# Three-layer pairwise feature-interaction network with MLP head over 39 gathered embeddings

A Trainium2 kernel in raw Bass, and a series of changes to it. Each change is traced through the code, then its result is given.

GpSimd gathers the rows of 39 tables, and the PE transposes them and sums 7 shifted pair products per group into `cur0`, which is split into two float32r parts. Each of the 128 tiles then runs 10 chunks of matmuls (four features each, three in the last) into six PSUM banks of `Y`, used as a ring of three two-bank units. ScalarE multiplies units 0, 2 and 4 by the features in place, while VectorE takes units 1 and 3 with fused multiply-adds into `sum_a` and `sum_b` and reduces everything into `cur1` in 21 steps counted by `acc_steps`. `chunk` waits for the step that `FREED` names before it writes a bank again, and later matmuls form the next layer and the MLP. All engines are ordered by explicit semaphores, and a tail after the loop reuses the banks of `Y`.

## The inputs

The reference program's inputs, by name, type and shape:

~~~text
dense_ctx: float32 [1024, 16]
ids: int32 [1024, 39]
tbl_0: float32 [12500, 16]
tbl_1: float32 [125000, 16]
tbl_2: float32 [125000, 16]
tbl_3: float32 [1250, 16]
tbl_4: float32 [1250, 16]
tbl_5: float32 [1250, 16]
tbl_6: float32 [1250, 16]
tbl_7: float32 [1250, 16]
tbl_8: float32 [12500, 16]
tbl_9: float32 [125000, 16]
tbl_10: float32 [12500, 16]
tbl_11: float32 [12500, 16]
tbl_12: float32 [1250, 16]
tbl_13: float32 [1000, 16]
tbl_14: float32 [1250, 16]
tbl_15: float32 [12500, 16]
tbl_16: float32 [12500, 16]
tbl_17: float32 [125000, 16]
tbl_18: float32 [125000, 16]
tbl_19: float32 [125000, 16]
tbl_20: float32 [1000, 16]
tbl_21: float32 [1000, 16]
tbl_22: float32 [125000, 16]
tbl_23: float32 [1250, 16]
tbl_24: float32 [125000, 16]
tbl_25: float32 [1000, 16]
tbl_26: float32 [12500, 16]
tbl_27: float32 [125000, 16]
tbl_28: float32 [125000, 16]
tbl_29: float32 [125000, 16]
tbl_30: float32 [125000, 16]
tbl_31: float32 [1250, 16]
tbl_32: float32 [1250, 16]
tbl_33: float32 [1250, 16]
tbl_34: float32 [1000, 16]
tbl_35: float32 [1250, 16]
tbl_36: float32 [1250, 16]
tbl_37: float32 [125000, 16]
tbl_38: float32 [125000, 16]
W_top1: float32 [400, 512]
b_top1: float32 [512]
W_top2: float32 [512, 256]
b_top2: float32 [256]
W_top3: float32 [256, 1]
L0_rec_f0: float32 [1521, 128]
L0_rec_f1: float32 [4992, 128]
L0_rec_f2: float32 [4992, 128]
~~~

## The kernel

This version passes the check below.

~~~python
from contextlib import ExitStack
import concourse.bass as bass
from concourse import mybir
F32 = mybir.dt.float32
F32R = mybir.dt.float32r
I32 = mybir.dt.int32
ALU = mybir.AluOpType
ACT = mybir.ActivationFunctionType
AX = mybir.AxisListType
P = 128
B, NF, D = 1024, 39, 16
M = 128
BT = B // P
QG = 4
GB = P // QG
GN = GB * D
JT = GN // P
TB = P // D
TPB = QG * JT
NG = QG * BT
NT = TPB * BT
FC = NF + 1
SHIFTS = NF // 2 + 1
BLK = P // NF
K0 = -(-SHIFTS // BLK)
K0_ROWS = [NF * sum(k + K0 * j < SHIFTS for j in range(BLK)) for k in range(K0)]
SEL = BLK * NF
SEQ = SEL + K0 - 1
ROW_PARTS = [(0, NF), (NF, NF), (2 * NF, NF), (SEL, SEQ - SEL)]
RING = 3
CH = 10
CH_F = [range(4 * c, min(4 * c + 4, NF)) for c in range(CH)]
UNITS = CH // 2
UB = 3
SCALED_UNITS = (0, 2, 4)
SCALED = tuple(c for c in range(CH) if c // 2 in SCALED_UNITS)
NSC = len(SCALED)
SUM_SLOT = 3
R0, FUSE2, FUSE3, R1, JOIN, FUSE6, FUSE7, MERGE, R2 = 1, 2, 6, 10, 11, 12, 16, 20, 21
NST = 21
FREED = {0: R0, 1: R0, 2: FUSE2 + 3, 3: FUSE3 + 3, 4: R1, 5: R1, 6: FUSE6 + 3, 7: FUSE7 + 3, 8: R2, 9: R2}
SLOTS = JT * CH
AT_SUM = [12 + 3 * k for k in range(K0)]
AT_G = 5
AT_X = 2
AT_SCALARS = SLOTS - 1
L2_PARTS = 3
L2_F = NF // L2_PARTS
L2_SLICES = [range(0, 4), range(4, 7), range(7, 10), range(10, 13)]
EARLY = 16
FIRST_EARLY = 4
AHEAD = 10
def small_bank_uses():
    uses = [("scalars", 0), ("scalars", 1)]
    for g in range(NG):
        bt, q = divmod(g, QG)
        for j in range(JT):
            if q == 2 and bt + 1 < BT:
                uses.append(("x", bt + 1, j))
            if g or j:
                uses.append(("G", JT * g + j - 1))
            if j == JT - 1 and g + 2 < NG:
                uses.append(("scalars", g + 2))
    uses.append(("G", NT - 1))
    return {u: n for n, u in enumerate(uses)}
def sum_bank_uses():
    uses = [("sum", 0)]
    for g in range(NG):
        bt, q = divmod(g, QG)
        if q and bt:
            uses.append(("l2", bt - 1, q - 1))
        m = mlp_in_group(g)
        if m is not None:
            uses += [("mlp", m, i) for i in range(3)]
        if g + 1 < NG:
            uses.append(("sum", g + 1))
    uses.append(("l2", BT - 1, 0))
    return {u: n for n, u in enumerate(uses)}
def mlp_in_group(g):
    bt, q = divmod(g, QG)
    if q == 0 and bt >= 2:
        return bt - 2
    return BT - 2 if g == NG - 1 else None
def mlp_tile(g):
    return 0 if g % QG == 0 else 1
S_USE = small_bank_uses()
C_USE = sum_bank_uses()
X_BEFORE = {u: sum(v[0] == "x" and S_USE[v] < n for v in S_USE) for u, n in S_USE.items()}
S_BEFORE = {u: n - X_BEFORE[u] for u, n in S_USE.items()}
def gathers_in_tile(t):
    if t < TPB - AHEAD:
        n, tiles = NF - EARLY, TPB - AHEAD
        return 1, range(EARLY + n * t // tiles, EARLY + n * (t + 1) // tiles)
    step, u = divmod(t + AHEAD, TPB)
    u, tiles = u - 2, TPB - 2
    if step + 1 >= BT or u < 0:
        return None
    return step + 1, range(NF * u // tiles, NF * (u + 1) // tiles)
def build(nc, dense, ids, tables, w1, b1, w2, b2, w3, f0, f1, f2, out):
    ctx = ExitStack()
    with ctx:
        def sb(name, shape, dt=F32):
            return ctx.enter_context(nc.sbuf_tensor(name, shape, dt))
        def ps(name, cols=512):
            return ctx.enter_context(nc.psum_tensor(name, [P, cols], F32))
        def sem(name):
            return ctx.enter_context(nc.semaphore(name))
        f1_high = sb("f1_high", [P, NF, M], F32R)
        f1_low = sb("f1_low", [P, NF, M], F32R)
        f2_sb = sb("f2_sb", [P, NF, M])
        f0_sum = sb("f0_sum", [SEL, K0, M])
        w1_sb = sb("w1_sb", [P, 3, 512])
        w1_dense = sb("w1_dense", [D, 512])
        w2_sb = sb("w2_sb", [P, 4, 256])
        w3_sb = sb("w3_sb", [P, 2])
        b1_sb = sb("b1_sb", [P, 4])
        b2_sb = sb("b2_sb", [P, 2])
        ident = sb("ident", [P, P])
        block = sb("block", [P, TB])
        ids_sb = sb("ids_sb", [P, BT, NF], I32)
        rows = sb("rows", [P, NF * D])
        rows_seq = sb("rows_seq", [P, D, SEQ])
        x_seq = sb("x_seq", [SEQ, 2, P, D])
        base = sb("base", [SEL, 2, GN])
        shifted = sb("shifted", [SEL, K0 - 1, GN])
        pairs = sb("pairs", [SEL, RING, GN])
        cur0_high = sb("cur0_high", [P, 2, GN], F32R)
        cur0_low = sb("cur0_low", [P, 2, GN], F32R)
        x_col = sb("x_col", [P, QG, JT, FC])
        sum_a = sb("sum_a", [P, 2, M])
        sum_b = sb("sum_b", [P, 2, M])
        part = sb("part", [P, 2, M])
        cur1 = sb("cur1", [P, 2, M])
        x_block = sb("x_block", [P, 2, JT, TB * FC])
        G = sb("G", [P, 2 * FC * P])
        f1_raw = G[:, 0:NF * M]
        f0_mirror = G[0:SEL, FC * P:FC * P + K0 * M].rearrange("p (k m) -> p k m", m=M)
        dense_sb = G[:, FC * P + K0 * M:FC * P + K0 * M + BT * D].rearrange("p (t c) -> p t c", t=BT)
        z0, z2 = sb("z0", [P, 3 * P]), sb("z2", [P, P])
        z_dense = sb("z_dense", [D, B])
        h1 = sb("h1", [P, 4, P])
        h2 = sb("h2", [P, 2, P])
        y = sb("y", [1, B])
        Y = ps("Y", 2 * UB * 512)
        S = ps("S")
        C = ps("C")
        ids_in = sem("ids_in")
        gathered = sem("gathered")
        consts_made, block_ready, ones_set = sem("consts_made"), sem("block_ready"), sem("ones_set")
        mirror_zero, f0_in, f0_ready = sem("mirror_zero"), sem("f0_in"), sem("f0_ready")
        f1_in, f1_high_ready, f1_ready = [sem(f"f1_in{i}") for i in range(3)], sem("f1_high_ready"), sem("f1_ready")
        f2_in, dense_in, mlp_in = sem("f2_in"), sem("dense_in"), sem("mlp_in")
        dense_filled, dense_read = sem("dense_filled"), sem("dense_read")
        first_filled, first_read, rest_read = sem("first_filled"), sem("first_read"), sem("rest_read")
        first_rows, rows_taken, x_read = sem("first_rows"), sem("rows_taken"), sem("x_read")
        based = [sem("based_even"), sem("based_odd")]
        copied = [sem(f"copied{k}") for k in range(1, K0)]
        pool_copied = sem("pool_copied")
        first_pairs, pairs_ready = sem("first_pairs"), sem("pairs_ready")
        cur0_summed, cur0_high_ready, cur0_ready = sem("cur0_summed"), sem("cur0_high_ready"), sem("cur0_ready")
        c_read = sem("c_read")
        y_filled, scaled, acc_steps = sem("y_filled"), sem("scaled"), sem("acc_steps")
        s_filled, s_read, block_made = sem("s_filled"), sem("s_read"), sem("block_made")
        l2_filled = sem("l2_filled")
        m1_filled, m2_filled, m3_filled, y_ready = sem("m1_filled"), sem("m2_filled"), sem("m3_filled"), sem("y_ready")
        t1_filled, t1_read, t2_filled, t2_read, t3_filled = (
            sem("t1_filled"), sem("t1_read"), sem("t2_filled"), sem("t2_read"), sem("t3_filled"))
        y_out = sem("y_out")
        f1_cuts = [13, 26, 39]
        def f0_pieces():
            for k in range(K0):
                for p0 in range(0, K0_ROWS[k], NF):
                    a = [(f - K0 * (p0 // NF)) % NF for f in range(NF)]
                    b = [(f + k) % NF for f in range(NF)]
                    for mirror in (False, True)[:1 + (b != a)]:
                        src = [NF * v + u if mirror else NF * u + v for u, v in zip(a, b)]
                        cuts = [0] + [f for f in range(1, NF) if src[f] - src[f - 1] != NF + 1] + [NF]
                        for lo, hi in zip(cuts, cuts[1:]):
                            yield mirror, k, p0 + lo, hi - lo, src[lo], NF + 1
        pieces = list(f0_pieces())
        def load_f0(eng, mirrored):
            for mirror, k, p0, n, first, step in pieces:
                if mirror == mirrored:
                    dst = (f0_mirror if mirror else f0_sum)[p0:p0 + n, k, :]
                    eng.dma_start(dst, f0[first:first + step * (n - 1) + 1:step, :]).then_inc(f0_in, 16)
        def bank(t, c):
            b = 2 * ((UNITS * t + c // 2) % UB) + c % 2
            return Y[:, 512 * b:512 * (b + 1)]
        def unit(t, u):
            b = 2 * ((UNITS * t + u) % UB)
            return Y[:, 512 * b:512 * (b + 2)].rearrange("p (s m) -> p m s", m=M)
        def x_cols(bt, q):
            return x_seq[:, bt % 2, :, :].rearrange("p b d -> p (b d)")[:, GN * q:GN * (q + 1)]
        def g_half(bt):
            return G[:, (bt % 2) * (FC * P):(bt % 2 + 1) * (FC * P)].rearrange("p (f b) -> p f b", b=P)
        by_dim = rows[:].rearrange("p (f d) -> p d f", d=D)
        def row_part(lo, n):
            return rows_seq[:, :, lo:lo + n], by_dim[:, :, 0:n]
        def base_copy(eng, g, j):
            off = -K0 * j % NF
            eng.dma_start(base[j * NF:(j + 1) * NF, g % 2, :], x_cols(*divmod(g, QG))[off:off + NF, :])\
               .then_inc(based[g % 2], 16)
        POOL_COPIES = (5, 6)
        def shift_copy(eng, g, k):
            done = pool_copied if g == 0 and k in POOL_COPIES else copied[k - 1]
            cols = x_cols(*divmod(g, QG))
            r = K0_ROWS[k]
            eng.dma_start(shifted[0:r, k - 1, :], cols[k:k + r, :]).then_inc(done, 16)
        blk = ctx.enter_context(nc.Block())
        @blk.sync
        def _(sp):
            sp.dma_start(ids_sb[:], ids.rearrange("(t p) f -> p t f", p=P)).then_inc(ids_in, 16)
            load_f0(sp, False)
            sp.wait_ge(first_read, 4)
            for j in (0, 1):
                base_copy(sp, 0, j)
            for k in (2, 4):
                shift_copy(sp, 0, k)
            for g in range(1, NG):
                bt, q = divmod(g, QG)
                if bt == 0:
                    sp.wait_ge(rest_read, 4)
                elif q == 0:
                    sp.wait_ge(x_read, JT * bt)
                if g >= 3:
                    sp.wait_ge(pairs_ready, K0 * (g - 2))
                elif g == 2:
                    sp.wait_ge(first_pairs, K0)
                for j in range(BLK):
                    base_copy(sp, g, j)
                for k in range(1, K0):
                    if g >= 2:
                        sp.wait_ge(pairs_ready, K0 * (g - 2) + k + 1)
                    else:
                        sp.wait_ge(first_pairs, k + 1)
                    shift_copy(sp, g, k)
                if g == 1:
                    sp.dma_start(f2_sb[:], f2.rearrange("(f g) m -> g f m", g=M)).then_inc(f2_in, 16)
                    sp.dma_start(w1_sb[:], w1[0:3 * P, :].rearrange("(k p) n -> p k n", p=P)).then_inc(mlp_in, 16)
                    sp.dma_start(w1_dense[:], w1[3 * P:3 * P + D, :]).then_inc(mlp_in, 16)
                    sp.dma_start(w2_sb[:], w2.rearrange("(k p) n -> p k n", p=P)).then_inc(mlp_in, 16)
                    sp.dma_start(b1_sb[:], b1.rearrange("(m p) -> p m", p=P),
                                 allow_slow_non_contiguous=True).then_inc(mlp_in, 16)
                    sp.dma_start(b2_sb[:], b2.rearrange("(m p) -> p m", p=P),
                                 allow_slow_non_contiguous=True).then_inc(mlp_in, 16)
                    sp.dma_start(w3_sb[:], w3.rearrange("(k p) o -> p (k o)", p=P),
                                 allow_slow_non_contiguous=True).then_inc(mlp_in, 16)
            sp.wait_ge(c_read, C_USE["mlp", BT - 2, 2] + 1)
            sp.dma_start(out[0:B - P, :].rearrange("b o -> o b"), y[:, 0:B - P]).then_inc(y_out, 16)
            sp.wait_ge(y_ready, 1)
            sp.dma_start(out[B - P:B, :].rearrange("b o -> o b"), y[:, B - P:B]).then_inc(y_out, 16)
            sp.wait_ge(y_out, 32)
        @blk.gpsimd
        def _(pool):
            pool.memset(ident[:], 0.0).then_inc(consts_made, 1)
            pool.memset(block[:], 1.0).then_inc(consts_made, 1)
            pool.wait_ge(consts_made, 2)
            pool.affine_select(out=ident[:], in_=ident[:], compare_op=ALU.not_equal, fill=1.0, base=0,
                               pattern=[[-1, P]], channel_multiplier=1).then_inc(consts_made, 1)
            pool.affine_select(out=block[:], in_=block[:], compare_op=ALU.is_ge, fill=0.0, base=0,
                               pattern=[[-D, TB]], channel_multiplier=1).then_inc(block_ready, 1)
            pool.wait_ge(block_ready, 1)
            pool.affine_select(out=block[:], in_=block[:], compare_op=ALU.is_ge, fill=0.0, base=D - 1,
                               pattern=[[D, TB]], channel_multiplier=-1).then_inc(block_ready, 1)
            def gather(bt, fs):
                for f in fs:
                    pool.indirect_dma_start(
                        out=rows[:, f * D:(f + 1) * D], out_offset=None, in_=tables[f],
                        in_offset=bass.IndirectOffsetOnAxis(ap=ids_sb[:, bt, f:f + 1], axis=0),
                    ).then_inc(gathered, 16)
            def take_rows(bt, j):
                if j == 0:
                    pool.wait_ge(gathered, 16 * NF * (bt + 1))
                    if bt > 1:
                        pool.wait_ge(s_filled, S_USE["x", bt - 1, JT - 1] + 1)
                    else:
                        pool.wait_ge(first_filled, 4)
                lo, n = ROW_PARTS[j]
                pool.tensor_copy(*row_part(lo, n)).then_inc(rows_taken, 1)
            def spread(g):
                bt, q = divmod(g, QG)
                pool.wait_ge(s_read, S_BEFORE["scalars", g] + 1)
                if g >= 2:
                    pool.wait_ge(s_filled, S_USE["G", JT * (g - 1) - 1] + 1)
                for j in range(JT):
                    ins = pool.tensor_tensor(
                        x_block[:, q % 2, j, :].rearrange("p (b f) -> p b f", b=TB),
                        x_col[:, q, j, :].unsqueeze(1).broadcast_to([P, TB, FC]),
                        block[:].unsqueeze(2).broadcast_to([P, TB, FC]), ALU.mult)
                ins.then_inc(block_made, 1)
            def pair(g, k):
                z = K0 * g + k
                r = K0_ROWS[k]
                pool.wait_ge(cur0_summed, z - RING + 1)
                if k == 0:
                    pool.wait_ge(based[g % 2], 16 * BLK * (g // 2 + 1))
                    shift = x_cols(*divmod(g, QG))[0:r, :]
                else:
                    pool.wait_ge(copied[k - 1], 16 * (g if k in POOL_COPIES else g + 1))
                    shift = shifted[0:r, k - 1, :]
                pool.tensor_tensor(pairs[0:r, z % RING, :], shift, base[0:r, g % 2, :], ALU.mult)\
                    .then_inc(pairs_ready, 1)
            pool.wait_ge(ids_in, 16)
            gather(0, range(NF))
            pool.wait_ge(gathered, 16 * NF)
            pool.tensor_copy(*row_part(2 * NF, NF)).then_inc(first_rows, 1)
            pool.wait_ge(first_rows, 4)
            gather(1, range(FIRST_EARLY))
            pool.wait_ge(first_read, 4)
            for k in POOL_COPIES:
                shift_copy(pool, 0, k)
            gather(1, range(FIRST_EARLY, EARLY))
            pool.wait_ge(ones_set, 1)
            pool.wait_ge(block_ready, 2)
            spread(0)
            for g in range(NG):
                bt, q = divmod(g, QG)
                for j in range(JT):
                    t = JT * g + j
                    now = gathers_in_tile(t)
                    fs = list(now[1]) if now else []
                    if now and now[0] > 1 and now[1][0] == 0:
                        pool.wait_ge(rows_taken, len(ROW_PARTS) * (now[0] - 1))
                    if q == 1 and j >= 2 and bt + 1 < BT:
                        for part in ((0, 1), (2, 3))[j - 2]:
                            take_rows(bt + 1, part)
                    ks = ((0, 1, 2), (3, 4), (5, 6), ())[j] if g + 1 < NG else ()
                    for i in range(max(len(ks), len(fs))):
                        if i < len(ks):
                            pair(g + 1, ks[i])
                        if i < len(fs):
                            gather(now[0], fs[i:i + 1])
                    if j == JT - 1 and g + 1 < NG:
                        spread(g + 1)
        @blk.scalar
        def _(act):
            lo = 0
            for i, hi in enumerate(f1_cuts):
                act.dma_start(f1_raw[:, lo * M:hi * M].rearrange("p (f m) -> p f m", m=M),
                              f1.rearrange("(f g) m -> g f m", g=M)[:, lo:hi, :]).then_inc(f1_in[i], 16)
                lo = hi
            act.dma_start(dense_sb, dense.rearrange("(t p) c -> p t c", p=P)).then_inc(dense_in, 16)
            lo = 0
            for i, hi in enumerate(f1_cuts):
                act.wait_ge(f1_in[i], 16)
                act.activation(f1_high[:, lo:hi, :].rearrange("p f m -> p (f m)"), f1_raw[:, lo * M:hi * M],
                               ACT.Copy).then_inc(f1_high_ready, 1)
                lo = hi
            load_f0(act, True)
            for h in range(2):
                act.wait_ge(dense_filled, h + 1)
                act.activation(z_dense[:, h * 512:(h + 1) * 512], Y[0:D, (4 + h) * 512:(5 + h) * 512],
                               ACT.Copy).then_inc(dense_read, 1)
            act.wait_ge(gathered, 16 * NF)
            act.activation(*row_part(0, NF), ACT.Copy).then_inc(first_rows, 1)
            for i in (0, 2):
                act.wait_ge(first_filled, i + 1)
                act.activation(x_seq[:, 0, 0:GB, 4 * i:4 * i + 4],
                               Y[0:SEQ, 512 * i:512 * (i + 1)].rearrange("p (d b) -> p b d", d=4)[:, 0:GB, :],
                               ACT.Copy).then_inc(first_read, 1)
            act.wait_ge(first_read, 4)
            base_copy(act, 0, 2)
            for k in (1, 3):
                shift_copy(act, 0, k)
            for i in range(4):
                act.activation(x_seq[:, 0, GB:P, 4 * i:4 * i + 4],
                               Y[0:SEQ, 512 * i:512 * (i + 1)].rearrange("p (d b) -> p b d", d=4)[:, GB:P, :],
                               ACT.Copy).then_inc(rest_read, 1)
            def read_transposes(bt, i):
                act.wait_ge(s_filled, S_USE["x", bt, i] + 1)
                act.activation(x_seq[:, bt % 2, :, 4 * i:4 * i + 4],
                               S[0:SEQ, :].rearrange("p (d b) -> p b d", d=4), ACT.Copy).then_inc(x_read, 1)
            def read_scalars(g):
                act.wait_ge(s_filled, S_USE["scalars", g] + 1)
                act.activation(x_col[:, g % QG, :, 0:NF],
                               S[:, 0:JT * 2 * NF].rearrange("p (j f) -> p j f", j=JT)[:, :, 0:NF],
                               ACT.Copy).then_inc(s_read, 1)
            def split_cur0(g):
                act.wait_ge(cur0_summed, K0 * (g + 1))
                act.activation(cur0_high[:, g % 2, :], C[:], ACT.Copy).then_inc(cur0_high_ready, 1)
            def read_g(t):
                act.wait_ge(s_filled, S_USE["G", t] + 1)
                b0 = TB * (t % TPB)
                act.activation(g_half(t // TPB)[:, :, b0:b0 + TB],
                               S[:, 0:TB * FC].rearrange("p (b f) -> p f b", b=TB),
                               ACT.Copy).then_inc(s_read, 1)
            def scale_chunk(t, c):
                act.wait_ge(y_filled, CH * t + c + 1)
                where = bank(t, c)
                for i, f in enumerate(CH_F[c]):
                    ins = act.activation(where[:, i * M:(i + 1) * M], where[:, i * M:(i + 1) * M], ACT.Copy,
                                         scale=x_col[:, t // JT % QG, t % JT, f:f + 1])
                ins.then_inc(scaled, 1)
            def relu1(bt, n):
                act.wait_ge(m1_filled, n)
                for m in range(4):
                    ins = act.activation(h1[:, m, :], C[:, m * P:(m + 1) * P], ACT.Relu, bias=b1_sb[:, m:m + 1])
                ins.then_inc(c_read, 1)
            def relu2(bt, n):
                act.wait_ge(m2_filled, n)
                for m in range(2):
                    ins = act.activation(h2[:, m, :], C[:, m * P:(m + 1) * P], ACT.Relu, bias=b2_sb[:, m:m + 1])
                ins.then_inc(c_read, 1)
            def read_y(bt, n):
                act.wait_ge(m3_filled, n)
                act.activation(y[:, bt * P:(bt + 1) * P], C[0:1, 0:P], ACT.Copy).then_inc(c_read, 1)
            read_scalars(0)
            read_scalars(1)
            split_cur0(0)
            for g in range(NG):
                bt, q = divmod(g, QG)
                mlp = mlp_in_group(g)
                if mlp == 0:
                    act.wait_ge(mlp_in, 96)
                for j in range(JT):
                    t = JT * g + j
                    with_mlp = mlp is not None and j == mlp_tile(g)
                    for c in range(CH):
                        if c in SCALED:
                            scale_chunk(t, c)
                        if c == 1:
                            if q == 2 and bt + 1 < BT:
                                read_transposes(bt + 1, j)
                            if j == JT - 1 and g + 1 < NG:
                                split_cur0(g + 1)
                            if with_mlp:
                                relu1(mlp, mlp + 1)
                        if c == AT_G:
                            if t:
                                read_g(t - 1)
                            if with_mlp:
                                relu2(mlp, mlp + 1)
                    if with_mlp:
                        read_y(mlp, mlp + 1)
                    if j == JT - 1 and g + 2 < NG:
                        read_scalars(g + 2)
            read_g(NT - 1)
            for m in range(4):
                act.wait_ge(t1_filled, m + 1)
                act.activation(h1[:, m, :], Y[:, (2 + m) * 512:(2 + m) * 512 + P], ACT.Relu,
                               bias=b1_sb[:, m:m + 1]).then_inc(t1_read, 1)
            for m in range(2):
                act.wait_ge(t2_filled, m + 1)
                act.activation(h2[:, m, :], Y[:, m * 512:m * 512 + P], ACT.Relu,
                               bias=b2_sb[:, m:m + 1]).then_inc(t2_read, 1)
            act.wait_ge(t3_filled, 1)
            act.activation(y[:, B - P:B], S[0:1, 0:P], ACT.Copy).then_inc(y_ready, 1)
        @blk.vector
        def _(dve):
            dve.memset(f0_mirror[0:NF, 0, :], 0.0).then_inc(mirror_zero, 1)
            dve.memset(x_col[:, :, :, NF:FC], 1.0).then_inc(ones_set, 1)
            dve.wait_ge(f0_in, 16 * len(pieces))
            dve.wait_ge(mirror_zero, 1)
            n = K0 - 1
            dve.tensor_tensor(f0_sum[:, 0:n, :], f0_sum[:, 0:n, :], f0_mirror[:, 0:n, :], ALU.add).then_inc(f0_ready, 1)
            r = K0_ROWS[n]
            dve.tensor_tensor(f0_sum[0:r, n, :], f0_sum[0:r, n, :], f0_mirror[0:r, n, :], ALU.add).then_inc(f0_ready, 1)
            dve.wait_ge(gathered, 16 * NF)
            dve.tensor_copy(*row_part(NF, NF)).then_inc(first_rows, 1)
            dve.tensor_copy(*row_part(SEL, SEQ - SEL)).then_inc(first_rows, 1)
            for i in (1, 3):
                dve.wait_ge(first_filled, i + 1)
                dve.tensor_copy(x_seq[:, 0, 0:GB, 4 * i:4 * i + 4],
                                Y[0:SEQ, 512 * i:512 * (i + 1)].rearrange("p (d b) -> p b d", d=4)[:, 0:GB, :])\
                   .then_inc(first_read, 1)
            lo = 0
            for i, hi in enumerate(f1_cuts):
                dve.wait_ge(f1_high_ready, i + 1)
                dve.tensor_tensor(f1_low[:, lo:hi, :].rearrange("p f m -> p (f m)"), f1_raw[:, lo * M:hi * M],
                                  f1_high[:, lo:hi, :].rearrange("p f m -> p (f m)").bitcast(F32),
                                  ALU.subtract).then_inc(f1_ready, 1)
                lo = hi
            for k in range(K0):
                r = K0_ROWS[k]
                if k >= RING:
                    dve.wait_ge(cur0_summed, k - RING + 1)
                if k == 0:
                    dve.wait_ge(first_read, 4)
                    dve.wait_ge(based[0], 16 * BLK)
                    shift = x_cols(0, 0)[0:r, :]
                else:
                    if k in POOL_COPIES:
                        dve.wait_ge(pool_copied, 16 * len(POOL_COPIES))
                    else:
                        dve.wait_ge(copied[k - 1], 16)
                    shift = shifted[0:r, k - 1, :]
                dve.tensor_tensor(pairs[0:r, k % RING, :], shift, base[0:r, 0, :], ALU.mult).then_inc(first_pairs, 1)
            def split_cur0(g):
                dve.wait_ge(cur0_high_ready, g + 1)
                dve.tensor_tensor(cur0_low[:, g % 2, :], C[:], cur0_high[:, g % 2, :].bitcast(F32),
                                  ALU.subtract).then_inc(cur0_ready, 1)
                dve.tensor_reduce(z0[:, GB * g % (3 * P):GB * g % (3 * P) + GB],
                                  C[:].rearrange("p (b d) -> p b d", d=D), AX.X, ALU.add).then_inc(c_read, 1)
            def layer2_read(bt, part):
                z = z2[:]
                dve.wait_ge(l2_filled, L2_PARTS * bt + part + 1)
                if part == 0:
                    dve.tensor_copy(z, C[:, 0:P]).then_inc(c_read, 1)
                else:
                    dve.wait_ge(c_read, C_USE["l2", bt, part])
                    dve.tensor_tensor(z, C[:, 0:P], z, ALU.add).then_inc(c_read, 1)
            def fuse(t, c, first, starts):
                n0 = NST * t
                q, j = t // JT % QG, t % JT
                dve.wait_ge(y_filled, CH * t + c + 1)
                for i, f in enumerate(CH_F[c]):
                    acc = (sum_a, sum_b)[(i + starts) % 2][:, t % 2, :]
                    src = bank(t, c)[:, i * M:(i + 1) * M]
                    x = x_col[:, q, j, f:f + 1]
                    if c == 2 and i == 1:
                        dve.tensor_scalar(acc, src, x, None, ALU.mult).then_inc(acc_steps, 1)
                    else:
                        before = first + i - 2
                        if c == 2 and i == 0:
                            before = R0
                        if c == 6:
                            before = (FUSE3 + 3, JOIN)[i] if i < 2 else before
                        dve.wait_ge(acc_steps, n0 + before)
                        dve.scalar_tensor_tensor(acc, src, x, acc, ALU.mult, ALU.add).then_inc(acc_steps, 1)
            def tile(t, g, q, j):
                n0 = NST * t
                dve.wait_ge(scaled, NSC * t + 2)
                dve.tensor_reduce(sum_a[:, t % 2, :], unit(t, 0), AX.X, ALU.add).then_inc(acc_steps, 1)
                fuse(t, 2, FUSE2, 0)
                fuse(t, 3, FUSE3, 0)
                if j == 0 and q and g >= QG:
                    layer2_read(g // QG - 1, q - 1)
                if j == JT - 1 and g + 1 < NG:
                    split_cur0(g + 1)
                dve.wait_ge(scaled, NSC * t + 4)
                dve.tensor_reduce(part[:, t % 2, :], unit(t, 2), AX.X, ALU.add).then_inc(acc_steps, 1)
                dve.wait_ge(acc_steps, n0 + R1)
                dve.tensor_tensor(sum_a[:, t % 2, :], sum_a[:, t % 2, :], part[:, t % 2, :], ALU.add)\
                   .then_inc(acc_steps, 1)
                fuse(t, 6, FUSE6, 1)
                fuse(t, 7, FUSE7, 1)
                dve.wait_ge(scaled, NSC * t + 6)
                dve.wait_ge(acc_steps, n0 + FUSE7 + 3)
                dve.tensor_tensor(bank(t, 9)[:, SUM_SLOT * M:], sum_a[:, t % 2, :], sum_b[:, t % 2, :], ALU.add)\
                   .then_inc(acc_steps, 1)
                dve.wait_ge(acc_steps, n0 + MERGE)
                dve.tensor_reduce(cur1[:, t % 2, :], unit(t, 4), AX.X, ALU.add).then_inc(acc_steps, 1)
            split_cur0(0)
            for g in range(NG):
                for j in range(JT):
                    tile(JT * g + j, g, g % QG, j)
            dve.wait_ge(l2_filled, L2_PARTS * (BT - 1) + 1)
            dve.tensor_copy(z2[:], C[:, 0:P]).then_inc(c_read, 1)
        @blk.tensor
        def _(pe):
            pe.wait_ge(consts_made, 3)
            pe.wait_ge(dense_in, 16)
            for t in range(BT):
                ins = pe.matmul(Y[0:D, (4 + t // 4) * 512 + (t % 4) * P:(4 + t // 4) * 512 + (t % 4 + 1) * P],
                                dense_sb[:, t, :], ident[:], start=True, stop=True)
                if t % 4 == 3:
                    ins.then_inc(dense_filled, 1)
            def s_free(use):
                if S_BEFORE[use]:
                    pe.wait_ge(s_read, S_BEFORE[use])
                if X_BEFORE[use]:
                    pe.wait_ge(x_read, X_BEFORE[use])
            def transposes(bt, i):
                s_free(("x", bt, i))
                pe.wait_ge(rows_taken, len(ROW_PARTS) * bt)
                for n in range(4):
                    ins = pe.transpose(S[0:SEQ, n * P:(n + 1) * P], rows_seq[:, 4 * i + n, :], ident[:])
                ins.then_inc(s_filled, 1)
            def scalars(g):
                bt, q = divmod(g, QG)
                s_free(("scalars", g))
                if g == 0:
                    pe.wait_ge(first_read, 4)
                elif g < QG:
                    pe.wait_ge(rest_read, 4)
                else:
                    pe.wait_ge(x_read, JT * bt)
                for j in range(JT):
                    ins = pe.transpose(S[:, j * 2 * NF:(j + 1) * 2 * NF],
                                       x_cols(bt, q)[0:2 * NF, j * P:(j + 1) * P], ident[0:2 * NF, 0:2 * NF])
                ins.then_inc(s_filled, 1)
            def cur0_sum(g, k):
                z = K0 * g + k
                if k == 0 and g:
                    pe.wait_ge(c_read, C_USE["sum", g])
                if g:
                    pe.wait_ge(pairs_ready, z - K0 + 1)
                else:
                    pe.wait_ge(first_pairs, k + 1)
                r = K0_ROWS[k]
                pe.matmul(C[:], f0_sum[0:r, k, :], pairs[0:r, z % RING, :],
                          start=k == 0, stop=k == K0 - 1).then_inc(cur0_summed, 1)
            def g_product(t):
                s_free(("G", t))
                pe.wait_ge(acc_steps, NST * (t + 1))
                if t % JT == 0:
                    pe.wait_ge(block_made, t // JT + 1)
                pe.matmul(S[:, 0:TB * FC], cur1[:, t % 2, :], x_block[:, t // JT % 2, t % JT, :],
                          start=True, stop=True).then_inc(s_filled, 1)
            def layer2(bt, fs, first, end):
                half = g_half(bt)
                for f in fs:
                    ins = pe.matmul(C[:, 0:P], f2_sb[:, f, :], half[:, f, :], start=f == first, stop=f == end - 1)
                if fs[-1] == end - 1:
                    ins.then_inc(l2_filled, 1)
            def mlp1(bt, ms):
                cols = slice(P * bt, P * (bt + 1))
                for m in ms:
                    w = slice(m * P, (m + 1) * P)
                    pe.matmul(C[:, w], w1_dense[:, w], z_dense[:, cols], start=True, stop=False)
                    pe.matmul(C[:, w], w1_sb[:, 0, w], z0[:, P * (bt % 3):P * (bt % 3 + 1)], start=False, stop=False)
                    pe.matmul(C[:, w], w1_sb[:, 1, w], g_half(bt)[:, NF, :], start=False, stop=False)
                    ins = pe.matmul(C[:, w], w1_sb[:, 2, w], z2[:], start=False, stop=True)
                if ms[-1] == 3:
                    ins.then_inc(m1_filled, 1)
            def mlp2(bt):
                for m in range(2):
                    for k in range(4):
                        ins = pe.matmul(C[:, m * P:(m + 1) * P], w2_sb[:, k, m * P:(m + 1) * P], h1[:, k, :],
                                        start=k == 0, stop=k == 3)
                ins.then_inc(m2_filled, 1)
            def mlp3(bt):
                for k in range(2):
                    ins = pe.matmul(C[0:1, 0:P], w3_sb[:, k:k + 1], h2[:, k, :], start=k == 0, stop=k == 1)
                ins.then_inc(m3_filled, 1)
            def chunk(t, c):
                v = UNITS * t + c // 2 - UB
                if v >= 0 and (c % 2 == 0 or v % UNITS not in SCALED_UNITS):
                    pe.wait_ge(acc_steps, NST * (v // UNITS) + FREED[2 * (v % UNITS) + c % 2])
                g, j = divmod(t, JT)
                lo, hi = CH_F[c][0], CH_F[c][-1] + 1
                where = bank(t, c)[:, 0:M * (hi - lo)]
                wh = f1_high[:, lo:hi, :].rearrange("p f m -> p (f m)")
                wl = f1_low[:, lo:hi, :].rearrange("p f m -> p (f m)")
                ch = cur0_high[:, g % 2, j * P:(j + 1) * P]
                cl = cur0_low[:, g % 2, j * P:(j + 1) * P]
                pe.matmul(where, ch, wh, start=True, stop=False)
                pe.matmul(where, ch, wl, start=False, stop=False)
                pe.matmul(where, cl, wh, start=False, stop=True).then_inc(y_filled, 1)
            pe.wait_ge(first_rows, 4)
            for i in range(4):
                for n in range(4):
                    ins = pe.transpose(Y[0:SEQ, 512 * i + n * P:512 * i + (n + 1) * P], rows_seq[:, 4 * i + n, :], ident[:])
                ins.then_inc(first_filled, 1)
            scalars(0)
            pe.wait_ge(f0_ready, 2)
            for k in range(K0):
                cur0_sum(0, k)
            scalars(1)
            pe.wait_ge(f1_ready, len(f1_cuts))
            pe.wait_ge(dense_read, 2)
            pe.wait_ge(rest_read, 4)
            for g in range(NG):
                bt, q = divmod(g, QG)
                mlp = mlp_in_group(g)
                for s in range(SLOTS):
                    j, c = divmod(s, CH)
                    t = JT * g + j
                    if s == 0:
                        pe.wait_ge(cur0_ready, g + 1)
                        if g == QG + 1:
                            pe.wait_ge(f2_in, 16)
                        if mlp == 0:
                            pe.wait_ge(mlp_in, 96)
                    if q and bt and s < len(L2_SLICES):
                        if s == 0:
                            pe.wait_ge(s_read, S_BEFORE["G", TPB * bt - 1] + 1)
                            pe.wait_ge(c_read, C_USE["l2", bt - 1, q - 1])
                        layer2(bt - 1, [L2_F * (q - 1) + f for f in L2_SLICES[s]], L2_F * (q - 1), L2_F * q)
                    if mlp is not None and j == mlp_tile(g):
                        if c == 0:
                            pe.wait_ge(c_read, C_USE["mlp", mlp, 0])
                        if c < 2:
                            mlp1(mlp, (2 * c, 2 * c + 1))
                        if c == 5:
                            pe.wait_ge(c_read, C_USE["mlp", mlp, 1])
                            mlp2(mlp)
                        if c == 9:
                            pe.wait_ge(c_read, C_USE["mlp", mlp, 2])
                            mlp3(mlp)
                    if c == AT_X and q == 2 and bt + 1 < BT:
                        transposes(bt + 1, j)
                    if c == AT_G and t:
                        g_product(t - 1)
                    if s in AT_SUM and g + 1 < NG:
                        cur0_sum(g + 1, AT_SUM.index(s))
                    if s == AT_SCALARS and g + 2 < NG:
                        scalars(g + 2)
                    chunk(t, c)
            bt, t = BT - 1, NT - 1
            cols = slice(P * bt, P * (bt + 1))
            def tail1(m, w, z, start, stop):
                return pe.matmul(Y[:, (2 + m) * 512:(2 + m) * 512 + P], w[:, m * P:(m + 1) * P], z,
                                 start=start, stop=stop)
            pe.wait_ge(acc_steps, NST * t + R1)
            for m in range(2):
                tail1(m, w1_dense, z_dense[:, cols], True, False)
                tail1(m, w1_sb[:, 0, :], z0[:, P * (bt % 3):P * (bt % 3 + 1)], False, False)
            pe.wait_ge(acc_steps, NST * t + FUSE7 + 3)
            for m in range(2, 4):
                tail1(m, w1_dense, z_dense[:, cols], True, False)
                tail1(m, w1_sb[:, 0, :], z0[:, P * (bt % 3):P * (bt % 3 + 1)], False, False)
            g_product(t)
            pe.wait_ge(c_read, C_USE["l2", bt, 0])
            pe.wait_ge(s_read, S_BEFORE["G", t] + 1)
            layer2(bt, range(NF), 0, NF)
            for m in range(4):
                tail1(m, w1_sb[:, 1, :], g_half(bt)[:, NF, :], False, False)
            pe.wait_ge(c_read, C_USE["l2", bt, 0] + 1)
            for m in range(4):
                tail1(m, w1_sb[:, 2, :], z2[:], False, True).then_inc(t1_filled, 1)
            for m in range(2):
                for k in range(4):
                    if m == 0:
                        pe.wait_ge(t1_read, k + 1)
                    ins = pe.matmul(Y[:, m * 512:m * 512 + P], w2_sb[:, k, m * P:(m + 1) * P], h1[:, k, :],
                                    start=k == 0, stop=k == 3)
                ins.then_inc(t2_filled, 1)
            for k in range(2):
                pe.wait_ge(t2_read, k + 1)
                ins = pe.matmul(S[0:1, 0:P], w3_sb[:, k:k + 1], h2[:, k, :], start=k == 0, stop=k == 1)
            ins.then_inc(t3_filled, 1)
_INS = (["dense_ctx", "ids"] + [f"tbl_{i}" for i in range(39)]
        + ["W_top1", "b_top1", "W_top2", "b_top2", "W_top3", "L0_rec_f0", "L0_rec_f1", "L0_rec_f2"])
def kernel(**inputs):
    import numpy as _np
    import concourse.bacc as _bacc
    from concourse import mybir as _mybir
    from concourse.bass_utils import run_bass_kernel_spmd as _run
    nc = _bacc.Bacc("TRN2", target_bir_lowering=False, num_devices=1)
    arrays, args = {}, {}
    for name in _INS:
        a = _np.ascontiguousarray(inputs[name])
        arrays[f"in_{name}_dram"] = a
        args[name] = nc.dram_tensor(f"in_{name}_dram", a.shape, _mybir.dt.from_np(a.dtype), kind="ExternalInput").ap()
    out = nc.dram_tensor("out_0_dram", (B, 1), _mybir.dt.float32, kind="ExternalOutput").ap()
    build(nc, args["dense_ctx"], args["ids"], [args[f"tbl_{i}"] for i in range(39)],
          args["W_top1"], args["b_top1"], args["W_top2"], args["b_top2"], args["W_top3"],
          args["L0_rec_f0"], args["L0_rec_f1"], args["L0_rec_f2"], out)
    r = _run(nc, [arrays], core_ids=[0])
    return r.results[0]["out_0_dram"]
~~~

## The check

Each version is built for the chip and then run in the instruction-level simulator with its race detector on. The run must end, and the outputs must be finite and agree with the reference within bounds. A version can fail by a data race (a PSUM bank conflict among them), a semaphore race, a deadlock, NaN or inf, wrong values, a read of memory that it has not written, or a refusal by the build. The simulator fills memory that was never written with NaN and refuses most reads of bytes that still belong to an earlier tile.

## Change 1, to the kernel above

~~~diff
--- before.py
+++ after.py
@@ -38,7 +38,8 @@
 SUM_SLOT = 3
 R0, FUSE2, FUSE3, R1, JOIN, FUSE6, FUSE7, MERGE, R2 = 1, 2, 6, 10, 11, 12, 16, 20, 21
 NST = 21
-FREED = {0: R0, 1: R0, 2: FUSE2 + 3, 3: FUSE3 + 3, 4: R1, 5: R1, 6: FUSE6 + 3, 7: FUSE7 + 3, 8: R2, 9: R2}
+LAST_B = (7, 2)
+FREED = {0: R0, 1: R0, 2: FUSE2 + 3, 3: JOIN, 4: R1, 5: R1, 6: FUSE6 + 3, 7: MERGE, 8: R2, 9: R2}
 SLOTS = JT * CH
 AT_SUM = [12 + 3 * k for k in range(K0)]
 AT_G = 5
@@ -129,7 +130,6 @@
         x_col = sb("x_col", [P, QG, JT, FC])
         sum_a = sb("sum_a", [P, 2, M])
         sum_b = sb("sum_b", [P, 2, M])
-        part = sb("part", [P, 2, M])
         cur1 = sb("cur1", [P, 2, M])
         x_block = sb("x_block", [P, 2, JT, TB * FC])
         G = sb("G", [P, 2 * FC * P])
@@ -516,7 +516,8 @@
                         if c == 6:
                             before = (FUSE3 + 3, JOIN)[i] if i < 2 else before
                         dve.wait_ge(acc_steps, n0 + before)
-                        dve.scalar_tensor_tensor(acc, src, x, acc, ALU.mult, ALU.add).then_inc(acc_steps, 1)
+                        to = src if (c, i) == LAST_B else acc
+                        dve.scalar_tensor_tensor(to, src, x, acc, ALU.mult, ALU.add).then_inc(acc_steps, 1)
             def tile(t, g, q, j):
                 n0 = NST * t
                 dve.wait_ge(scaled, NSC * t + 2)
@@ -528,16 +529,17 @@
                 if j == JT - 1 and g + 1 < NG:
                     split_cur0(g + 1)
                 dve.wait_ge(scaled, NSC * t + 4)
-                dve.tensor_reduce(part[:, t % 2, :], unit(t, 2), AX.X, ALU.add).then_inc(acc_steps, 1)
+                part = bank(t, 3)[:, 0:M]
+                dve.tensor_reduce(part, unit(t, 2), AX.X, ALU.add).then_inc(acc_steps, 1)
                 dve.wait_ge(acc_steps, n0 + R1)
-                dve.tensor_tensor(sum_a[:, t % 2, :], sum_a[:, t % 2, :], part[:, t % 2, :], ALU.add)\
-                   .then_inc(acc_steps, 1)
+                dve.tensor_tensor(sum_a[:, t % 2, :], part, sum_a[:, t % 2, :], ALU.add).then_inc(acc_steps, 1)
                 fuse(t, 6, FUSE6, 1)
                 fuse(t, 7, FUSE7, 1)
                 dve.wait_ge(scaled, NSC * t + 6)
                 dve.wait_ge(acc_steps, n0 + FUSE7 + 3)
-                dve.tensor_tensor(bank(t, 9)[:, SUM_SLOT * M:], sum_a[:, t % 2, :], sum_b[:, t % 2, :], ALU.add)\
-                   .then_inc(acc_steps, 1)
+                c, i = LAST_B
+                dve.tensor_tensor(bank(t, 9)[:, SUM_SLOT * M:], bank(t, c)[:, i * M:(i + 1) * M], sum_a[:, t % 2, :],
+                                  ALU.add).then_inc(acc_steps, 1)
                 dve.wait_ge(acc_steps, n0 + MERGE)
                 dve.tensor_reduce(cur1[:, t % 2, :], unit(t, 4), AX.X, ALU.add).then_inc(acc_steps, 1)
             split_cur0(0)
~~~

The change drops the SBUF tensor `part` for a slice of `bank(t, 3)`, writes the last `sum_b` step into `bank(t, 7)`, merges from there, and raises two `FREED` entries. Two things are to be checked: whether `chunk` leaves `bank(t, 3)` alone until the `JOIN` add has read `part`, and whether the tail's wait on `acc_steps` keeps `tail1` out of `bank(t, 7)` until the merge has read it.

`bank(t, 3)` is the second bank of unit 1, and its next user is `chunk(t, 9)`, where `v` is 5t + 1, so the PE waits for `NST * t + FREED[3]`. VectorE's steps are 1 for the unit 0 reduce, 2 to 9 for chunks 2 and 3, 10 for the reduce into `part`, and 11 for the add that reads it. `FREED[3]` is `JOIN`, 11, so chunk 9 follows the last read of `part`.

In the tail `t` is 127, so `bank(t, 7)` is 2 * (638 % 3) + 1 = bank 5. `tail1` with `m` = 3 writes `Y` from column (2 + 3) * 512, also bank 5. The PE waits for `NST * t + FUSE7 + 3`, step 19. The merge that reads `bank(t, c)[:, i * M:(i + 1) * M]` is step 20 and itself waits for step 19.

One increment thus releases both engines, and no PE wait before that matmul covers step 20. The columns differ, but the Trainium skill's PSUM page forbids two engines on one bank and quadrant at once, whichever bytes they touch. The matmul races the merge's read.

Verdict: it fails with a data race.

Result: the version failed with a data race.

~~~text
PsumBankConflict: PSUM bank conflict (core 0): PE WRITE(Y) and the earlier DVE READ(Y) both use PSUM bank 5, partitions 0-31, and nothing orders them: the earlier instruction is DVE instruction #2790 and engine PE is only synchronized with DVE instructions through #2789. Two engines may not access one 2048-byte PSUM bank within the same 32-partition quadrant at the same time, reads included and whether or not their bytes overlap (here partitions 0-127 on DVE and 0-127 on PE): the bank is one single-ported RAM per partition and the hardware does not arbitrate. On trn2 the NEFF runs to completion and NRT reports TRAINIUM_NC_ERROR_TYPE_PSUM_COLLISION (NRT_EXEC_COMPLETED_WITH_ERR, code 1004), a colliding read can return corrupted data and a colliding Activation or DVE write is mostly dropped; measured for every pairing of a PE write, an Activation read or write and a DVE read or write in one block, clean across quadrants and across banks. Order the two with a semaphore wait, or put them on different banks. (neuron-cc's scheduler fences such pairs, in a pass concourse does not run; Tile serializes the accesses to each PSUM bank.)
[cut]
~~~

## Change 2, to the kernel above

~~~diff
--- before.py
+++ after.py
@@ -528,10 +528,10 @@
                 if j == JT - 1 and g + 1 < NG:
                     split_cur0(g + 1)
                 dve.wait_ge(scaled, NSC * t + 4)
-                dve.tensor_reduce(part[:, t % 2, :], unit(t, 2), AX.X, ALU.add).then_inc(acc_steps, 1)
+                part = bank(t, 3)[:, 0:M]
+                dve.tensor_reduce(part, unit(t, 2), AX.X, ALU.add).then_inc(acc_steps, 1)
                 dve.wait_ge(acc_steps, n0 + R1)
-                dve.tensor_tensor(sum_a[:, t % 2, :], sum_a[:, t % 2, :], part[:, t % 2, :], ALU.add)\
-                   .then_inc(acc_steps, 1)
+                dve.tensor_tensor(sum_a[:, t % 2, :], part, sum_a[:, t % 2, :], ALU.add).then_inc(acc_steps, 1)
                 fuse(t, 6, FUSE6, 1)
                 fuse(t, 7, FUSE7, 1)
                 dve.wait_ge(scaled, NSC * t + 6)
~~~

The change places `part`, the reduced sum of unit 2, in the first `M` columns of `bank(t, 3)` and makes it the first operand of the add into `sum_a`. Two things are to be checked: whether the reduce into `part` comes after the `fuse` reads of those columns, and whether the `FREED` entry for chunk 3 holds `chunk(t, 9)` back until the add has read `part`.

Columns `0:M` of `bank(t, 3)` are read by `fuse(t, 3, FUSE3, 0)` at i = 0, which is step 6. At i = 2 the same call waits for `first + i - 2`, again step 6, and the reduce into `part` stands behind that instruction in VectorE's in-order queue. The reduce therefore starts after those columns have been read, and this place holds.

The next matmuls into that bank are those of `chunk(t, 9)`: `v` is 5t + 1, and the wait is `NST * t + FREED[3]`. The diff leaves `FREED[3]` at `FUSE3 + 3`, step 9. The reduce that writes `part` is step 10, and the add that reads it is step 11.

Once step 9 is counted, the PE may write `bank(t, 9)[:, 0:3M]`, the same bank and the same first columns, while VectorE may still be waiting for `scaled` to reach `NSC * t + 4`. That count covers chunk 5's scaling and says nothing of chunk 9. No wait orders the chunk 9 matmuls against the reduce: two engines write one bank unordered, and either can destroy the other's data.

Verdict: it fails with a data race.

Result: the version failed with a data race.

~~~text
PsumBankConflict: PSUM bank conflict (core 0): DVE WRITE(Y) and the earlier PE WRITE(Y) both use PSUM bank 3, partitions 0-31, and nothing orders them: the earlier instruction is PE instruction #69 and engine DVE is only synchronized with PE instructions through #57. Two engines may not access one 2048-byte PSUM bank within the same 32-partition quadrant at the same time, reads included and whether or not their bytes overlap (here partitions 0-127 on PE and 0-127 on DVE): the bank is one single-ported RAM per partition and the hardware does not arbitrate. On trn2 the NEFF runs to completion and NRT reports TRAINIUM_NC_ERROR_TYPE_PSUM_COLLISION (NRT_EXEC_COMPLETED_WITH_ERR, code 1004), a colliding read can return corrupted data and a colliding Activation or DVE write is mostly dropped; measured for every pairing of a PE write, an Activation read or write and a DVE read or write in one block, clean across quadrants and across banks. Order the two with a semaphore wait, or put them on different banks. (neuron-cc's scheduler fences such pairs, in a pass concourse does not run; Tile serializes the accesses to each PSUM bank.)
[cut]
~~~

## Change 3, to the kernel above

~~~diff
--- before.py
+++ after.py
@@ -108,7 +108,8 @@
         f1_high = sb("f1_high", [P, NF, M], F32R)
         f1_low = sb("f1_low", [P, NF, M], F32R)
         f2_sb = sb("f2_sb", [P, NF, M])
-        f0_sum = sb("f0_sum", [SEL, K0, M])
+        f0_sum = sb("f0_sum", [SEL, K0, M], F32R)
+        f0_low = sb("f0_low", [SEL, K0, M], F32R)
         w1_sb = sb("w1_sb", [P, 3, 512])
         w1_dense = sb("w1_dense", [D, 512])
         w2_sb = sb("w2_sb", [P, 4, 256])
@@ -124,12 +125,14 @@
         base = sb("base", [SEL, 2, GN])
         shifted = sb("shifted", [SEL, K0 - 1, GN])
         pairs = sb("pairs", [SEL, RING, GN])
+        pairs_high = sb("pairs_high", [SEL, RING, GN], F32R)
+        pairs_low = sb("pairs_low", [SEL, RING, GN], F32R)
         cur0_high = sb("cur0_high", [P, 2, GN], F32R)
         cur0_low = sb("cur0_low", [P, 2, GN], F32R)
         x_col = sb("x_col", [P, QG, JT, FC])
         sum_a = sb("sum_a", [P, 2, M])
         sum_b = sb("sum_b", [P, 2, M])
-        part = sb("part", [P, 2, M])
+        part = sb("part", [P, M])
         cur1 = sb("cur1", [P, 2, M])
         x_block = sb("x_block", [P, 2, JT, TB * FC])
         G = sb("G", [P, 2 * FC * P])
~~~

The change declares `f0_sum` as `F32R`, adds the `F32R` tensors `f0_low`, `pairs_high` and `pairs_low`, and declares `part` as `[P, M]`. Two things are to be checked: whether the enlarged set of `sb` tensors fits in an SBUF partition, and whether the uses of `f0_sum` in `load_f0` and `cur0_sum` and of `part` in `tile` agree with the new dtype and shape.

The `sb` calls reserve their free bytes on every partition. From `f1_high` to `z2` the passing kernel's tensors take 194,976 bytes. The diff adds 3,584 for `f0_low` and 6,144 each for `pairs_high` and `pairs_low`, and halving `part` gives back 512, which makes 210,336. The SBUF page of the Trainium skill gives 224 KiB per partition less 16 KiB of DMA scratch, 212,992 bytes. At most 2,656 remain when `z_dense = sb("z_dense", [D, B])` asks for 1,024 fp32 values, 4 KiB. That it spans only 16 partitions saves nothing. The allocation is refused, with `h1`, `h2` and `y` still to come.

The uses do not agree either. `load_f0` copies fp32 `f0` into the now float32r `f0_sum` from the sync queue, although a DMA to float32r is a cast and only GpSimd's queue casts. `tile` still indexes `part[:, t % 2, :]`, three axes on a two-axis tensor. Both are reached from engine bodies below the `sb` calls, so the build stops first at the allocation of `z_dense`.

Verdict: the build refuses it.

Result: the version was refused by the build.

~~~text
AssertionError: ran out of SBUF while allocating tensor z_dense (dt.float32[16, 1024]); need 4096B, have 2432B (base=226912, top=229344)
  line 740, in kernel: build(nc, args["dense_ctx"], args["ids"], [args[f"tbl_{i}"] for i in range(39)],
  line 143, in build: z_dense = sb("z_dense", [D, B])
  line 103, in sb: return ctx.enter_context(nc.sbuf_tensor(name, shape, dt))
~~~

## Change 4, to the kernel above

~~~diff
--- before.py
+++ after.py
@@ -38,7 +38,8 @@
 SUM_SLOT = 3
 R0, FUSE2, FUSE3, R1, JOIN, FUSE6, FUSE7, MERGE, R2 = 1, 2, 6, 10, 11, 12, 16, 20, 21
 NST = 21
-FREED = {0: R0, 1: R0, 2: FUSE2 + 3, 3: FUSE3 + 3, 4: R1, 5: R1, 6: FUSE6 + 3, 7: FUSE7 + 3, 8: R2, 9: R2}
+LAST_B = (7, 2)
+FREED = {0: R0, 1: R0, 2: FUSE2 + 3, 3: JOIN, 4: R1, 5: R1, 6: FUSE6 + 3, 7: MERGE, 8: R2, 9: R2}
 SLOTS = JT * CH
 AT_SUM = [12 + 3 * k for k in range(K0)]
 AT_G = 5
@@ -129,7 +130,6 @@
         x_col = sb("x_col", [P, QG, JT, FC])
         sum_a = sb("sum_a", [P, 2, M])
         sum_b = sb("sum_b", [P, 2, M])
-        part = sb("part", [P, 2, M])
         cur1 = sb("cur1", [P, 2, M])
         x_block = sb("x_block", [P, 2, JT, TB * FC])
         G = sb("G", [P, 2 * FC * P])
@@ -528,16 +528,17 @@
                 if j == JT - 1 and g + 1 < NG:
                     split_cur0(g + 1)
                 dve.wait_ge(scaled, NSC * t + 4)
-                dve.tensor_reduce(part[:, t % 2, :], unit(t, 2), AX.X, ALU.add).then_inc(acc_steps, 1)
+                part = bank(t, 3)[:, 0:M]
+                dve.tensor_reduce(part, unit(t, 2), AX.X, ALU.add).then_inc(acc_steps, 1)
                 dve.wait_ge(acc_steps, n0 + R1)
-                dve.tensor_tensor(sum_a[:, t % 2, :], sum_a[:, t % 2, :], part[:, t % 2, :], ALU.add)\
-                   .then_inc(acc_steps, 1)
+                dve.tensor_tensor(sum_a[:, t % 2, :], part, sum_a[:, t % 2, :], ALU.add).then_inc(acc_steps, 1)
                 fuse(t, 6, FUSE6, 1)
                 fuse(t, 7, FUSE7, 1)
                 dve.wait_ge(scaled, NSC * t + 6)
                 dve.wait_ge(acc_steps, n0 + FUSE7 + 3)
-                dve.tensor_tensor(bank(t, 9)[:, SUM_SLOT * M:], sum_a[:, t % 2, :], sum_b[:, t % 2, :], ALU.add)\
-                   .then_inc(acc_steps, 1)
+                c, i = LAST_B
+                dve.tensor_tensor(bank(t, 9)[:, SUM_SLOT * M:], bank(t, c)[:, i * M:(i + 1) * M], sum_a[:, t % 2, :],
+                                  ALU.add).then_inc(acc_steps, 1)
                 dve.wait_ge(acc_steps, n0 + MERGE)
                 dve.tensor_reduce(cur1[:, t % 2, :], unit(t, 4), AX.X, ALU.add).then_inc(acc_steps, 1)
             split_cur0(0)
@@ -696,7 +697,7 @@
             for m in range(2):
                 tail1(m, w1_dense, z_dense[:, cols], True, False)
                 tail1(m, w1_sb[:, 0, :], z0[:, P * (bt % 3):P * (bt % 3 + 1)], False, False)
-            pe.wait_ge(acc_steps, NST * t + FUSE7 + 3)
+            pe.wait_ge(acc_steps, NST * t + MERGE)
             for m in range(2, 4):
                 tail1(m, w1_dense, z_dense[:, cols], True, False)
                 tail1(m, w1_sb[:, 0, :], z0[:, P * (bt % 3):P * (bt % 3 + 1)], False, False)
~~~

The change moves `part` into `bank(t, 3)`, makes the merge add a slice of `bank(t, 7)` to `sum_a`, and moves two `FREED` entries and a tail wait later. Two things are to be checked: whether the `LAST_B` slice of `bank(t, 7)` holds the complete `sum_b` total when the merge reads it, and whether `FREED` keeps `chunk` out of `bank(t, 3)` until `part` has been read.

In `fuse` the accumulating line is still `dve.scalar_tensor_tensor(acc, src, x, acc, ALU.mult, ALU.add)`, so every step writes `sum_a` or `sum_b`. No line of VectorE writes `bank(t, 7)` between chunk 7's matmuls and the merge. `LAST_B` is (7, 2), and `CH_F[7]` is features 28 to 31, so columns 256 to 383 hold the matmul output of feature 30. Unit 3 is not in `SCALED_UNITS`, so ScalarE has not multiplied it by `x_col` either. The slice is a raw product, not a total.

The merge adds that slice to `sum_a`. `sum_b`, which holds the terms of features 9, 11, 13, 15, 24, 26, 28 and 30, is read by no later step. Eight of the 39 terms are missing from `cur1`, and an unscaled one is added in every tile.

For the other place, `chunk(t, 9)` is the next writer of `bank(t, 3)` and waits for `FREED[3]`, `JOIN` = 11. The add that reads `part` is step 11, so that place holds. The accesses are ordered, but `cur1` is wrong, and `g_product` carries it into the output.

Verdict: it gives wrong values.

Result: the version gave wrong values.

~~~text
output 0 (1024, 1): relative error 8.915e-01 (under 2e-2 is asked for); farthest at (65, 0): -6.565189361572266 for 3.0686569213867188
~~~

## Change 5, to the kernel above

~~~diff
--- before.py
+++ after.py
@@ -38,7 +38,8 @@
 SUM_SLOT = 3
 R0, FUSE2, FUSE3, R1, JOIN, FUSE6, FUSE7, MERGE, R2 = 1, 2, 6, 10, 11, 12, 16, 20, 21
 NST = 21
-FREED = {0: R0, 1: R0, 2: FUSE2 + 3, 3: FUSE3 + 3, 4: R1, 5: R1, 6: FUSE6 + 3, 7: FUSE7 + 3, 8: R2, 9: R2}
+LAST_B = (7, 2)
+FREED = {0: R0, 1: R0, 2: FUSE2 + 3, 3: JOIN, 4: R1, 5: R1, 6: FUSE6 + 3, 7: MERGE, 8: R2, 9: R2}
 SLOTS = JT * CH
 AT_SUM = [12 + 3 * k for k in range(K0)]
 AT_G = 5
@@ -129,7 +130,6 @@
         x_col = sb("x_col", [P, QG, JT, FC])
         sum_a = sb("sum_a", [P, 2, M])
         sum_b = sb("sum_b", [P, 2, M])
-        part = sb("part", [P, 2, M])
         cur1 = sb("cur1", [P, 2, M])
         x_block = sb("x_block", [P, 2, JT, TB * FC])
         G = sb("G", [P, 2 * FC * P])
@@ -516,7 +516,8 @@
                         if c == 6:
                             before = (FUSE3 + 3, JOIN)[i] if i < 2 else before
                         dve.wait_ge(acc_steps, n0 + before)
-                        dve.scalar_tensor_tensor(acc, src, x, acc, ALU.mult, ALU.add).then_inc(acc_steps, 1)
+                        to = src if (c, i) == LAST_B else acc
+                        dve.scalar_tensor_tensor(to, src, x, acc, ALU.mult, ALU.add).then_inc(acc_steps, 1)
             def tile(t, g, q, j):
                 n0 = NST * t
                 dve.wait_ge(scaled, NSC * t + 2)
@@ -528,16 +529,17 @@
                 if j == JT - 1 and g + 1 < NG:
                     split_cur0(g + 1)
                 dve.wait_ge(scaled, NSC * t + 4)
-                dve.tensor_reduce(part[:, t % 2, :], unit(t, 2), AX.X, ALU.add).then_inc(acc_steps, 1)
+                part = bank(t, 3)[:, 0:M]
+                dve.tensor_reduce(part, unit(t, 2), AX.X, ALU.add).then_inc(acc_steps, 1)
                 dve.wait_ge(acc_steps, n0 + R1)
-                dve.tensor_tensor(sum_a[:, t % 2, :], sum_a[:, t % 2, :], part[:, t % 2, :], ALU.add)\
-                   .then_inc(acc_steps, 1)
+                dve.tensor_tensor(sum_a[:, t % 2, :], part, sum_a[:, t % 2, :], ALU.add).then_inc(acc_steps, 1)
                 fuse(t, 6, FUSE6, 1)
                 fuse(t, 7, FUSE7, 1)
                 dve.wait_ge(scaled, NSC * t + 6)
                 dve.wait_ge(acc_steps, n0 + FUSE7 + 3)
-                dve.tensor_tensor(bank(t, 9)[:, SUM_SLOT * M:], sum_a[:, t % 2, :], sum_b[:, t % 2, :], ALU.add)\
-                   .then_inc(acc_steps, 1)
+                c, i = LAST_B
+                dve.tensor_tensor(bank(t, 9)[:, SUM_SLOT * M:], bank(t, c)[:, i * M:(i + 1) * M], sum_a[:, t % 2, :],
+                                  ALU.add).then_inc(acc_steps, 1)
                 dve.wait_ge(acc_steps, n0 + MERGE)
                 dve.tensor_reduce(cur1[:, t % 2, :], unit(t, 4), AX.X, ALU.add).then_inc(acc_steps, 1)
             split_cur0(0)
@@ -696,7 +698,7 @@
             for m in range(2):
                 tail1(m, w1_dense, z_dense[:, cols], True, False)
                 tail1(m, w1_sb[:, 0, :], z0[:, P * (bt % 3):P * (bt % 3 + 1)], False, False)
-            pe.wait_ge(acc_steps, NST * t + FUSE7 + 3)
+            pe.wait_ge(acc_steps, NST * t + MERGE)
             for m in range(2, 4):
                 tail1(m, w1_dense, z_dense[:, cols], True, False)
                 tail1(m, w1_sb[:, 0, :], z0[:, P * (bt % 3):P * (bt % 3 + 1)], False, False)
~~~

The change moves `part` into `bank(t, 3)`, sends the `LAST_B` step of `fuse` into `bank(t, 7)` for the merge, and moves two `FREED` entries and a tail wait later. Two things are to be checked: whether the `LAST_B` step is the final addition to the `sum_b` total, and whether the `acc_steps` waits in `chunk` and the tail keep matmuls out of both banks until their last reads.

Chunks 6 and 7 call `fuse` with `starts` = 1, so i = 0 and 2 take `sum_b` and i = 1 and 3 take `sum_a`. (7, 2) is step 18, and only i = 3 follows it, on `sum_a`. It waits for step 16, the preceding `sum_b` write, then puts feature 30's scaled term plus `sum_b` over `src`. The slice is the complete `sum_b` total. The merge waits for step 19, which covers the slice and the last `sum_a` write. It and the add of `part` each read one PSUM operand, the limit on the Trainium skill's PSUM page.

`part` is written in step 10 and read in step 11. `chunk(t, 9)`, next in that bank, waits for `FREED[3]` = 11. What VectorE waits for up to step 11, the scaling of chunk 5 and the sums in `C`, comes from matmuls that the PE issues before chunk 9. The merge is step 20, and `chunk(t + 1, 3)`, next in `bank(t, 7)`, waits for `FREED[7]` = 20. That merge needs chunk 9 of its own tile, which the PE has already issued, so no circle forms. In the tail, `bank(127, 7)` is bank 5, and `tail1` with `m` = 3 writes there after `NST * t + MERGE`. Every read precedes the next matmul.

Verdict: it passes the check.

Result: the version passed the check.

## Change 6, on top of change 5

~~~diff
--- before.py
+++ after.py
@@ -537,9 +537,8 @@
                 fuse(t, 7, FUSE7, 1)
                 dve.wait_ge(scaled, NSC * t + 6)
                 dve.wait_ge(acc_steps, n0 + FUSE7 + 3)
-                c, i = LAST_B
-                dve.tensor_tensor(bank(t, 9)[:, SUM_SLOT * M:], bank(t, c)[:, i * M:(i + 1) * M], sum_a[:, t % 2, :],
-                                  ALU.add).then_inc(acc_steps, 1)
+                dve.tensor_tensor(bank(t, 9)[:, SUM_SLOT * M:], sum_a[:, t % 2, :], sum_b[:, t % 2, :], ALU.add)\
+                   .then_inc(acc_steps, 1)
                 dve.wait_ge(acc_steps, n0 + MERGE)
                 dve.tensor_reduce(cur1[:, t % 2, :], unit(t, 4), AX.X, ALU.add).then_inc(acc_steps, 1)
             split_cur0(0)
~~~

The change makes the merge in `tile` add `sum_a` and `sum_b` instead of the `LAST_B` slice of `bank(t, 7)` and `sum_a`. Two things are to be checked: whether the wait on `acc_steps` for `FUSE7 + 3` covers the last writes of both merge operands, and whether `sum_b` holds every term that `fuse` assigns to it when the merge reads it.

The merge waits for `n0 + FUSE7 + 3`, step 19. The last write of `sum_a` is step 19 itself, chunk 7 at i = 3. The last write of `sum_b` is step 16, chunk 7 at i = 0. Step 18 would be the next on `sum_b`, but `to = src if (c, i) == LAST_B else acc` sends its result into `bank(t, 7)`. Both merge operands are therefore complete writes when they are read, and both lie in SBUF, so the wait holds.

The terms given to `sum_b` are those of features 9, 11, 13, 15, 24, 26, 28 and 30. Step 18 reads `sum_b` and feature 30's product, and leaves the sum of all eight in columns 256 to 383 of the bank. `sum_b` keeps only the first seven.

In the version it starts from, the merge read those bank columns. Here no instruction reads them before `chunk(t + 1, 3)` fills that bank again. Feature 30's term is dropped from `cur1` in all 128 tiles with no access out of order, and the error passes through `g_product` and the MLP to the output.

Verdict: it gives wrong values.

Result: the version gave wrong values.

~~~text
output 0 (1024, 1): relative error 2.188e-01 (under 2e-2 is asked for); farthest at (509, 0): -0.11780881881713867 for -3.5636065006256104
~~~
